# A change to a kernel

A Trainium2 kernel in raw Bass. Each change is traced through the code before it is run; then its result is given, and at the end why.

## The inputs

From the reference program:

~~~python
kernel_name = 'mk_adaln_attn_ffn_d1_seqx_r8_3fd736'
~~~

The reference program's inputs, by name, type and shape:

~~~text
x: float32 [4, 256, 256]
cond_2048: float32 [4, 256]
L0_cond_W_ih: float32 [256, 768]
L0_cond_W_hh: float32 [256, 768]
L0_cond_b_ih: float32 [768]
L0_cond_b_hh: float32 [768]
L0_attn_Wq: float32 [256, 2048]
L0_attn_bq: float32 [2048]
L0_attn_Wk: float32 [256, 2048]
L0_attn_bk: float32 [2048]
L0_attn_Wv: float32 [256, 2048]
L0_attn_bv: float32 [2048]
L0_attn_Wo: float32 [2048, 256]
L0_attn_bo: float32 [256]
L0_cond2_W_emb: float32 [256, 512]
L0_cond2_b_emb: float32 [512]
L0_cond2_g_norm: float32 [256]
L0_cond2_W_qkv: float32 [256, 768]
L0_cond2_g_q: float32 [16]
L0_cond2_g_k: float32 [16]
L0_cond2_W_out: float32 [256, 256]
L0_ffn_gate_w: float32 [16, 256]
L0_ffn_expert_gate_up: float32 [16, 352, 256]
L0_ffn_expert_down: float32 [16, 256, 176]
L0_ffn_shared_gate_up: float32 [1408, 256]
L0_ffn_shared_down: float32 [256, 704]
L0_ffn_shared_gate_vec: float32 [1, 256]
~~~

## The kernel

This version passes the check below. Parts that the changes do not touch are left out, as marked.

~~~python
from contextlib import ExitStack
import numpy as np
import concourse.bass as bass
from concourse import mybir
P = 128
F32 = mybir.dt.float32
F32R = mybir.dt.float32r
FP16 = mybir.dt.float16
ACT = mybir.ActivationFunctionType
ALU = mybir.AluOpType
AX = mybir.AxisListType
B, T, D = 4, 256, 256
J = D // P
NT = B * T
TILES = NT // P
HALF = 512
H2, DH2 = 16, 16
TC = T // P
E, TOPK, INTER, SHARED = 16, 4, 176, 704
HID = E * INTER + SHARED
NCH = -(-HID // P)
H1, DH1 = 16, 128
# ... lines 23 to 29 stand in the diff
class Count:
    def __init__(self, sem):
        self.sem, self.n = sem, 0
    def inc(self, instruction, by=1):
# ... lines 34 to 36 left out
def cut(place, shapes):
    views, start = [], 0
    for shape in shapes:
        n = int(np.prod(shape[1:]))
        view = place[:, start:start + n]
        views.append(view.rearrange("p (a n) -> p a n", a=shape[1]) if len(shape) == 3 else view)
        start += n
    return views
def ahead(nc, stack, tag, shapes, sems, place=None):
    tensors = cut(place, shapes.values()) if place is not None else [
        stack.enter_context(nc.sbuf_tensor(f"{n}_{tag}", s, F32)) for n, s in shapes.items()]
    held = dict(zip(shapes, tensors))
# ... lines 49 to 55 stand in the diff
        def sb(name, shape, dt=F32):
            return ctx.enter_context(nc.sbuf_tensor(name, shape, dt))
        def sem(name):
            return ctx.enter_context(nc.semaphore(name))
# ... lines 60 to 64 left out
        wk_part = raws[:, 0:H1 * J * P].bitcast(FP16).rearrange("p (w h n) -> p w h n", w=2, h=H1)
        wk = q_part[:, 1, H1 // 2:].rearrange("p h b r c -> p (h b r c)").bitcast(F32) \
            .rearrange("p (h n) -> p h n", h=H1)
        wk_big = sb("wk_big", [P, J * P])
# ... lines 69 to 73 left out
        q_raw = sb("q_raw", [P, 2, B * QB])
# ... lines 75 to 77 left out
        bias = sb("bias_rows", [P, 4 * D], FP16)
# ... lines 79 to 92 left out
        R, Z, N = [[ctx.enter_context(nc.psum_tensor(f"g{g}{i}", [P, HALF], F32))
                    for i in range(2)] for g in "rzn"]
        loaded = {n: sem(f"ld_{n}") for n in ("x0", "xT", "wih", "whh", "bias", "cond", "wq", "emb", "wk")}
        bias_zero, inputs_ready = sem("bias_zero"), sem("inputs_ready")
        bias_one = sem("bias_one")
        x_one, x_ready = sem("x_one"), sem("x_ready")
        inputs_one, w_one_ready, w_ready = sem("inputs_one"), sem("w_one_ready"), sem("w_ready")
        wq_one, wq_ready, q_hi, q_split = sem("wq_one"), sem("wq_ready"), sem("q_hi"), sem("q_split")
        cleared = sem("cleared")
        r_psum, z_psum = sem("r_psum"), sem("z_psum")
# ... lines 103 to 109 stand in the diff
        add, times = new_scan[:, 0:24], new_scan[:, 24:48]
        n_twice = add.rearrange("p (c k) -> p c k", k=3)[:, :, 0:2]
        zh_and_minus_z = new_scan[:, 2:48].rearrange("p (a k) -> p a k", a=2)[:, :, 0:22:3]
        def part(par, q):
# ... lines 114 to 150 left out
        def _(pe):
# ... lines 152 to 182 left out
            for t in range(T):
# ... lines 184 to 210 left out
                if EMB <= t < EMB + 4 * J:
                    c, j = (t - EMB) // J, (t - EMB) % J
                    if t == EMB:
                        pe.wait_ge(loaded["emb"], 48)
                        pe.wait_ge(loaded["cond"], 16)
# ... lines 216 to 219 left out
                if blk and k == 0:
                    pe.wait_ge(h_stored, t)
                if blk:
                    n_key = t - QB
# ... lines 224 to 230 stand in the diff
                        pe.wait_ge(k_lo, n_key - 1)
                    for j in range(J):
                        for w, g in ((1, 0), (0, 0), (0, 1)):
                            mm = pe.matmul(q_bank[1 - t % 2][:, B * QB:2 * B * QB]
                                           .rearrange("p (b t) -> p b t", b=B),
                                           wk_part[:, w, k, j * P:(j + 1) * P],
                                           gp[:, g, j, :, (blk - 1) * QB:blk * QB],
# ... lines 238 to 264 left out
        def _(act):
# ... lines 266 to 275 left out
            for t in range(T):
# ... lines 277 to 283 left out
                nc.scalar.activation(z_gate[:], z_sum[:], ACT.Sigmoid,
                                     scale=1.0 / GS).then_inc(z_ready, 1)
# ... lines 286 to 288 left out
                if t >= QB:
# ... lines 290 to 296 left out
                    nc.scalar.activation(k_made[:, group % 2, 0, place, :],
                                         q_bank[1 - t % 2][:, B * QB:2 * B * QB], ACT.Identity,
                                         bias=bk_scaled[:, k:k + 1]).then_inc(k_hi, 1)
                if query_of(t):
                    _, c = query_of(t)
                    m = queries.index(t)
                    act.wait_ge(q_psum, m + 1)
                    nc.scalar.activation(q_raw[:, m % 2, :], q_bank[t % 2][:, 0:B * QB],
                                         ACT.Identity, bias=wq[:, c, J * P:J * P + 1],
                                         scale=1.0 / GS).then_inc(q_read, 1)
                if t == 0:
                    act.wait_ge(loaded["xT"], 16)
                if t < B:
                    nc.scalar.activation(x_part[:, 0, :, t], xT[:, :, t], ACT.Copy,
                                         scale=HS).then_inc(x_one, 1)
                if t == B:
                    act.wait_ge(loaded["wq"], 16)
                if EMB + 4 * J <= t < EMB + 4 * J + 2:
                    act.wait_ge(emb_psum, 1)
# ... lines 316 to 321 stand in the diff
        @block.vector
        def _(dve):
            nc.vector.memset(const[:], HS).then_inc(inputs_ready, 1)
# ... lines 325 to 332 left out
            def rest(out, raw, scale, one):
                return nc.vector.scalar_tensor_tensor(out=out, in0=raw, scalar=scale, in1=one,
                                                      op0=ALU.mult, op1=ALU.subtract)
# ... lines 336 to 347 left out
            nc.vector.tensor_scalar(part(0, 0), first, HS, None, ALU.mult).then_inc(h_one, 1)
            nc.vector.tensor_scalar(state(0), first, HS, None, ALU.mult).then_inc(cleared, 1)
            dve.wait_ge(h_one, 1)
            dve.wait_ge(cleared, 7)
            nc.vector.tensor_tensor(part(0, 1), state(0), part(0, 0), ALU.subtract) \
                .then_inc(h_two, 1)
            dve.wait_ge(inputs_one, 2)
            rest(flat(wih_part[:, 1]), flat(wih[:]), WS, flat(wih_part[:, 0])).then_inc(inputs_ready, 1)
            dve.wait_ge(w_one_ready, 1)
            rest(flat(w_two[:]), flat(whh[:]), WS, flat(w_one[:])).then_inc(w_ready, 1)
            for t in range(T):
                bp, k, cur = t // QB % 2, t % QB, t % 2
                nxt = 1 - cur
                if B <= t - 1 < B + H1:
# ... lines 362 to 367 stand in the diff
                        .then_inc(x_ready, 1)
                if t == EMB + 4 * J + 6:
                    dve.wait_ge(emb_act, 4)
                    nc.vector.tensor_scalar(gain[:].rearrange("p j b -> p (j b)"),
                                            emb[:, 0:J, :].rearrange("p j b -> p (j b)"), 1.0, None,
                                            ALU.add).then_inc(gain_ready, 1)
                if t == EMB + 4 * J + 8:
                    dve.wait_ge(gain_ready, 1)
                    for j in range(J):
                        nc.vector.tensor_scalar(gain[:, j, :], gain[:, j, :], gnorm[:, j:j + 1], None,
                                                ALU.mult).then_inc(gain_ready, 1)
# ... lines 379 to 386 stand in the diff
                                        AX.X, ALU.add).then_inc(z_sum_ready, 1)
                dve.wait_ge(t_in, 2 * t + 2)
                nc.vector.tensor_tensor_scan(t_scan[:], r_scan[:], N[bp][:, k * 24:(k + 1) * 24], 0.0,
                                             ALU.mult, ALU.add).then_inc(t_ready, 1)
                dve.wait_ge(z_ready, t + 1)
                nc.vector.tensor_tensor(zh_and_minus_z, z_gate[:].unsqueeze(1).to_broadcast([P, 2, 8]),
                                        state_and_minus_one(cur), ALU.mult).then_inc(h_in, 1)
                dve.wait_ge(h_in, 2 * t + 2)
                nc.vector.tensor_tensor_scan(hq[:, nxt, 0, :], times, add, 0.0,
                                             ALU.mult, ALU.add).then_inc(h_one, 1)
                nc.vector.tensor_tensor_scan(H[:, nxt, :], times, add, 0.0,
                                             ALU.mult, ALU.add).then_inc(h_new, 1)
# ... lines 399 to 404 stand in the diff
                    dve.wait_ge(k_hi, n_key + 1)
                    nc.vector.scalar_tensor_tensor(
                        out=k_made[:, group % 2, 1, place, :], in0=q_bank[1 - t % 2][:, B * QB:2 * B * QB],
                        scalar=bk_scaled[:, k:k + 1], in1=k_made[:, group % 2, 0, place, :],
# ... lines 409 to 414 stand in the diff
                nxt = 1 - t % 2
# ... lines 416 to 438 stand in the diff
                    src = q_raw[:, m % 2, :].rearrange("p (b t) -> p b t", b=B)
                    pool.wait_ge(q_read, m + 1)
                    nc.gpsimd.tensor_copy(q_part[:, 0, h, :, :, c], src).then_inc(q_hi, 1)
                    pool.wait_ge(q_hi, m + 1)
                    nc.gpsimd.tensor_tensor(q_part[:, 1, h, :, :, c], src, q_part[:, 0, h, :, :, c],
                                            ALU.subtract).then_inc(q_split, 1)
# ... lines 445 to 453 stand in the diff
    sp.dma_start(a["mask"][:], dram["mask"]).then_inc(a["const_in"], 16)
    sp.dma_start(a["ident"][:], dram["ident"]).then_inc(a["const_in"], 16)
    for row in (0, 32):
        sp.dma_start(a["bo"][row:row + 1, :], dram["bo"]).then_inc(a["const_in"], 16)
    sp.wait_ge(free, 1)
    sp.dma_start(x1[:], dram["xr"]).then_inc(a["x_in"], 16)
def attention_block(nc, dram, held, wq, wq_part, gp, q_part, x1, adaln, k_made, k_kept, k_out, load_ahead):
    GS = 512.0
    scale = float(DH1) ** -0.5
    units = H1 * B
    pairs = H1 // 2
    W = 2 * J * P
    with ExitStack() as ctx:
        def sb(name, shape, dt=F32):
            return ctx.enter_context(nc.sbuf_tensor(name, shape, dt))
# ... lines 469 to 475 stand in the diff
        kh = sb("kh", [P, 2, 2, H1, B * QB], FP16)
        vh = sb("vh", [P, 2, 2, B, TC, 2 * DH1], FP16)
        logits = k_made[:].rearrange("p a q h n -> p (a q h n)").bitcast(F32)[:, 0:6 * P] \
            .rearrange("p (a n) -> p a n", a=2)
# ... lines 480 to 489 stand in the diff
        rinv = sb("rinv", [P, 2, TC])
        acc = [ctx.enter_context(nc.psum_tensor(f"acc{i}", [P, HALF], F32)) for i in range(B)]
        S = [ctx.enter_context(nc.psum_tensor(f"S{i}", [P, HALF], F32)) for i in range(2)]
        TB = ctx.enter_context(nc.psum_tensor("TB", [P, HALF], F32))
# ... lines 494 to 505 stand in the diff
            "s_psum", "least_ready", "exp_done", "rinv_ready", "p_ready"))
        t_psum, pT_hi, pT_ready = sem("t_psum"), sem("pT_hi"), sem("pT_ready")
# ... lines 508 to 521 stand in the diff
            h, b, _, _ = unit(u)
            return h + 1 if 0 <= u < units and b == 0 and h + 1 < H1 else None
        def value_group(u):
            i, pr = u % (2 * B), u // (2 * B)
            return (pr + 1, i // TC, i % TC) if 0 <= u < units and pr + 1 < pairs else None
        def values_to(pr, b, sc):
            return B + 2 * B * (pr - 1) + TC * b + sc + 1
        def values_of(pr, b):
# ... lines 530 to 535 stand in the diff
        raw_at = {"k": slice(0, W), "v": slice(W, 2 * W), "o": slice(2 * W, 3 * W)}
        raw_scale = {"k": KS, "v": VS, "o": OS}
        block = ctx.enter_context(nc.Block())
        @block.sync
        def _(sp):
            def load_keys(h):
                sp.dma_start(kh[:, h % 2, :, 0:H1 - 1, :], k_kept[h][:, :, 0:H1 - 1, :]).then_inc(k_in[h % 2], 16)
            sp.wait_ge(k_out[0], 16 * (T - QB) // KSET)
# ... lines 544 to 560 stand in the diff
        def _(pe):
            def keys(h, bank):
                m = 0
                for j in range(J):
# ... lines 565 to 571 stand in the diff
            def values(pr, b, sc, out):
                m = 0
                for j in range(J):
# ... lines 575 to 581 stand in the diff
            def first_group(b):
                for sc in range(TC):
                    mm = values(0, b, sc, first_values[b][:, sc * 2 * DH1:(sc + 1) * 2 * DH1])
                mm.then_inc(v_psum, 1)
# ... lines 586 to 603 left out
            def outputs(u):
                _, b, pr, e = unit(u)
                m = 0
                for sc in range(TC):
                    cols, src = ((slice(0, T), slice(0, T)), (slice(P, T), slice(T, 3 * P)))[sc]
                    for v, p in ((0, 0), (0, 1), (1, 0)):
                        mm = pe.matmul(OB[:, cols], vh[:, pr % 2, v, b, sc, e * DH1:(e + 1) * DH1],
                                       pT[:, u % 2, p, src], start=(m == 0), stop=(m == 5),
# ... lines 612 to 614 left out
            def projected(u):
                _, b, pr, e = unit(u)
                for tc in range(TC):
# ... lines 618 to 652 stand in the diff
                    if value_group(u - 2):
                        pe.wait_ge(v_ready, values_to(*value_group(u - 2)))
                    if key_group(u - 2):
# ... lines 656 to 676 left out
                if u == 1:
                    pe.wait_ge(bo_ready, 1)
                    for b in range(B):
                        for tc in range(TC):
                            pe.matmul(acc[b][:, tc * D:(tc + 1) * D], ones[:], bo_part[:], start=(tc == 0),
                                      stop=False, skip_group_check=True)
                if key_group(u):
                    h = key_group(u)
                    pe.wait_ge(least_ready, 2 * (u + 2))
# ... lines 686 to 691 stand in the diff
                    pe.wait_ge(w_split["v"], splits("v", pr))
                    values(pr, b, sc, S[(u + 1) % 2][:, 0:2 * DH1]).then_inc(v_psum, 1)
        @block.scalar
        def _(act):
            def key_hi(h, bank):
                act.wait_ge(k_psum, h + 1)
                if h and value_group(B * (h - 1)):
                    act.wait_ge(v_psum, values_to(*value_group(B * (h - 1))))
                nc.scalar.activation(kh[:, h % 2, 0, H1 - 1], last_keys(bank), ACT.Identity,
                                     bias=k_bias[:, h // 2 % 2, h % 2:h % 2 + 1]).then_inc(k_hi, 1)
            def first_value_hi(b):
                act.wait_ge(v_psum, b + 1)
                nc.scalar.activation(vh[:, 0, 0, b].rearrange("p s d -> p (s d)"), first_values[b][:],
                                     ACT.Copy, scale=PS / (VS * HS)).then_inc(v_hi, 1)
            def value_hi(pr, b, sc, bank):
                act.wait_ge(v_psum, values_to(pr, b, sc))
                nc.scalar.activation(vh[:, pr % 2, 0, b, sc], bank[:, 0:2 * DH1],
                                     ACT.Copy, scale=PS / (VS * HS)).then_inc(v_hi, 1)
            def exps(u):
                if u >= 2:
                    act.wait_ge(t_psum, u - 1)
                for tc in range(TC):
                    c = slice(tc * P, (2 * tc + 1) * P)
                    act.wait_ge(least_ready, 2 * u + tc + 1)
                    a = nc.scalar.activation(probs[:, u % 2, c], logits[:, u % 2, c], ACT.Exp,
# ... lines 717 to 734 stand in the diff
            first_value_hi(1)
            first_value_hi(2)
            first_value_hi(3)
            for u in range(units + 1):
# ... lines 739 to 744 stand in the diff
                    exps(u + 1)
                if u >= 1:
                    _, _, pr, e = unit(u - 1)
# ... lines 748 to 752 left out
                    nc.scalar.activation(oT[:, (u - 1) % 3, 0, :], OB[:, 0:T], ACT.Identity,
                                         bias=v_bias[:, pr % 2, e:e + 1]).then_inc(oT_hi, 1)
                if u < units:
                    act.wait_ge(t_psum, u + 1)
                    nc.scalar.activation(pT[:, u % 2, 0, :], TB[:, 0:3 * P], ACT.Copy,
                                         scale=PS).then_inc(pT_hi, 1)
                if h == H1 - 2:
                    act.wait_ge(adaln["w_in"], 16 * len(ADALN_LOADS))
                    nc.scalar.activation(w_hi[:, part_of(b)], wqkv[:, part_of(b)], ACT.Copy,
                                         scale=WQS).then_inc(w_hi_ready, 1)
            nc.scalar.activation(root[:], ones[0:1, 0:1], ACT.Sqrt)
        @block.vector
        def _(dve):
            def rest(out, src, scalar, one, op=ALU.mult):
                return nc.vector.scalar_tensor_tensor(out=out, in0=src, scalar=scalar, in1=one, op0=op,
                                                      op1=ALU.subtract)
# ... lines 769 to 772 left out
            def first_value_lo(b):
                at = [vh[:, 0, p, b].rearrange("p s d -> p (s d)") for p in range(2)]
                dve.wait_ge(v_hi, b + 1)
                rest(at[1], first_values[b][:], PS / (VS * HS), at[0]).then_inc(v_ready, 1)
            def value_lo(pr, b, sc, bank):
                dve.wait_ge(v_hi, values_to(pr, b, sc))
                rest(vh[:, pr % 2, 1, b, sc], bank[:, 0:2 * DH1], PS / (VS * HS),
                     vh[:, pr % 2, 0, b, sc]).then_inc(v_ready, 1)
            def maxima(u):
                dve.wait_ge(s_psum, u + 1)
                for tc in range(TC):
                    c = slice(tc * P, (2 * tc + 1) * P)
                    a = nc.vector.tensor_tensor_reduce(
                        out=logits[:, u % 2, c], in0=S[u % 2][:, c], in1=mask[:, c],
                        scale=-scale / (KS * HS), scalar=3.0e38, op0=ALU.add, op1=ALU.min,
                        accum_out=least[:, u % 2, tc:tc + 1])
                    a.then_inc(least_ready, 1)
# ... lines 790 to 805 stand in the diff
                if b == 0:
                    dve.wait_ge(x_in, 16)
                nc.vector.scalar_tensor_tensor(out=rows, in0=acc[b][:], scalar=1.0 / (OS * OS),
                                               in1=rows, op0=ALU.mult, op1=ALU.add).then_inc(x1_ready, 1)
                dve.wait_ge(x1_ready, b + 1)
                for i in range(TC * b, TC * (b + 1)):
                    nc.vector.tensor_tensor_reduce(out=squares[:, i % TC], in0=x1[:, i, :], in1=x1[:, i, :],
                                                   scale=1.0, scalar=0.0, op0=ALU.mult, op1=ALU.add,
# ... lines 814 to 834 stand in the diff
                dve.wait_ge(k_out[i], 16 * (T - QB) // KSET)
            maxima(0)
            first_value_lo(1)
# ... lines 838 to 845 stand in the diff
                    maxima(u + 1)
                if value_group(u - 1):
                    value_lo(*value_group(u - 1), S[u % 2])
                if key_group(u - 1):
                    key_lo(key_group(u - 1), S[u % 2])
                if u + 1 < units:
                    inverse(u + 1)
                if u >= 1:
                    _, _, pr, e = unit(u - 1)
                    dve.wait_ge(oT_hi, u)
                    rest(oT[:, (u - 1) % 3, 1, :], OB[:, 0:T], v_bias[:, pr % 2, e:e + 1],
                         oT[:, (u - 1) % 3, 0, :], ALU.add).then_inc(oT_ready, 1)
                if u < units:
                    dve.wait_ge(pT_hi, u + 1)
                    rest(pT[:, u % 2, 1, :], TB[:, 0:3 * P], PS, pT[:, u % 2, 0, :]).then_inc(pT_ready, 1)
                if h == H1 - 2:
                    dve.wait_ge(w_hi_ready, b + 1)
                    rest(w_lo[:, part_of(b)], wqkv[:, part_of(b)], WQS, w_hi[:, part_of(b)])
# ... lines 864 to 867 left out
        @block.gpsimd
        def _(pool):
            big_use = []
# ... lines 871 to 877 stand in the diff
                                            ALU.mult, ALU.add)
                if n == "o":
                    nc.gpsimd.tensor_scalar(v_bias[:, pp, :], raw[:, pp, 3 * W + 2:3 * W + 4], OS, 0.0,
                                            ALU.mult, ALU.add)
                if big_use:
                    pool.wait_ge(w_split[big_use[-1][0]], splits(*big_use[-1]))
                big_use.append((n, pr))
# ... lines 885 to 891 stand in the diff
                for tc in range(TC):
                    c = slice(tc * P, (2 * tc + 1) * P)
                    a = nc.gpsimd.tensor_scalar(probs[:, u % 2, c], probs[:, u % 2, c],
                                                rinv[:, u % 2, tc:tc + 1], 0.0, ALU.mult, ALU.add)
                a.then_inc(p_ready, 1)
            split("o", 0)
            split("v", 1)
            weights(0)
            for u in range(units):
# ... lines 901 to 906 stand in the diff
                    split("k", pr + 1)
                if e == 1 and b == 1 and pr + 1 < pairs:
                    if pr:
                        pool.wait_ge(op_done, 2 * B * pr)
                    split("o", pr + 1)
                if e == 1 and b == 2 and pr + 2 < pairs:
                    pool.wait_ge(v_psum, values_of(pr, B - 1))
                    split("v", pr + 2)
ADALN_LOADS = ("gqk", "wqkv", "wout", "ident")
WQS = 64.0
def adaln_buffers(nc, stack, place):
    held = ahead(nc, stack, "adaln", {
        "wqkv": [P, J, 3 * D], "gqk": [P, 2 * D], "wout": [P, J, D], "ident": [P, P]},
        ("w_in",), place)
    for name, shape, dt in (("emb", [P, 4, B], F32), ("gain", [P, J, B], F32), ("ss", [P, TILES], F32),
                            ("w_hi", [P, J, 3 * D], FP16), ("w_lo", [P, J, 3 * D], FP16)):
        held[name] = stack.enter_context(nc.sbuf_tensor(f"{name}_adaln", shape, dt))
# ... lines 924 to 927 left out
def adaln_block(nc, dram, held, x1, yT, load_ahead):
    eps, scale = 1e-6, float(DH2) ** -0.5
# ... lines 930 to 936 left out
    with ExitStack() as ctx:
        def sb(name, shape, dt=F32):
            return ctx.enter_context(nc.sbuf_tensor(name, shape, dt))
        def sem(name):
            return ctx.enter_context(nc.semaphore(name))
# ... lines 942 to 983 left out
        qk_psum, v_psum, v_done = (sem(n) for n in ("qk_psum2", "v_psum2", "v_done"))
        sq_ready, ss2_ready, rms2_ready, rstd2_ready, qk_ready = (sem(n) for n in (
            "sq_ready", "ss2_ready", "rms2_ready", "rstd2_ready", "qk_ready2"))
        kg_ready, q_hi, k_hi, q_lo, k_lo = (sem(n) for n in ("kg_ready", "q_hi", "k_hi", "q_lo", "k_lo"))
# ... lines 988 to 1011 left out
        uses, bank, place, before = [], {}, {}, {}
# ... lines 1013 to 1345 left out
            def rest(i):
                pool.wait_ge(xhi_ready, i + 1)
                nc.gpsimd.tensor_tensor(x_lo[:, :, tile_cols(i)], x32[:, i % 2],
                                        x_hi[:, :, tile_cols(i)], ALU.subtract).then_inc(xlo_ready, 1)
# ... lines 1350 to 1384 left out
def ffn_block(nc, dram, held, x1, yT, cw_rows, out):
    WS, YS, HS = 64.0, 16.0, 16.0
    GS = WS * YS
# ... lines 1388 to 1391 left out
    with ExitStack() as ctx:
        def sb(name, shape, dt=F32):
            return ctx.enter_context(nc.sbuf_tensor(name, shape, dt))
        def sem(name):
            return ctx.enter_context(nc.semaphore(name))
# ... lines 1397 to 1407 left out
        pr = sb("pr", [P, TILES, E + PAD])
# ... lines 1409 to 1420 left out
        acc = [ctx.enter_context(nc.psum_tensor(f"fa{i}", [P, HALF], F32)) for i in range(4)]
# ... lines 1422 to 1619 left out
        def _(pool):
            for c in range(NCH):
                par = c % 2
                pool.wait_ge(wf_in[par], 16 * (c // 2 + 1))
                for cols, free, written, ready in ((slice(0, 4 * P), u_psum, gu_written, gu_ready),
# ... lines 1625 to 1632 left out
                    nc.gpsimd.tensor_tensor(w_lo[:, par, cols], w_big[:, par, cols], w_hi[:, par, cols],
                                            ALU.subtract).then_inc(ready, 1)
def program(nc, dram, out):
    with ExitStack() as late:
        def sb(stack, name, shape, dt=F32):
            return stack.enter_context(nc.sbuf_tensor(name, shape, dt))
        stored = late.enter_context(nc.semaphore("stored"))
        x1 = sb(late, "x1", [P, TILES, D])
        shared = sb(late, "shared", [P, H1 * (J * P + 1)])
        wq = shared[:].rearrange("p (h n) -> p h n", h=H1)
        adaln = adaln_buffers(nc, late, shared)
        with ExitStack() as early:
            gp = sb(early, "gp", [P, 2, J, B, T], FP16)
            wq_part = sb(early, "wq_part", [P, 2, H1, J * P], FP16)
            q_part = sb(early, "q_part", [P, 2, H1, B, QB, H1], FP16)
            attn = attention_buffers(nc, early)
# ... lines 1649 to 1655 stand in the diff
        yT = sb(late, "yT", [P, J, NT])
        ffn = ffn_buffers(nc, late)
        ffn["stored"] = stored
        cw_rows = nc.dram_tensor("cw_rows", [E, NT], F32).ap()
        adaln_block(nc, dram, adaln, x1, yT, lambda sp: ffn_loads(sp, dram, ffn))
        ffn_block(nc, dram, ffn, x1, yT, cw_rows, out)
def laid_out(x, cond_2048, L0_cond_W_ih, L0_cond_W_hh, L0_cond_b_ih, L0_cond_b_hh, **w):
    def rows_in(a):
        return np.ascontiguousarray(a.reshape(J, P, -1).transpose(1, 0, 2))
    def cols(a):
# ... lines 1666 to 1714 left out
    dram = {n: nc.dram_tensor(f"in_{n}", a.shape, F32, kind="ExternalInput").ap()
            for n, a in arrays.items()}
# ... lines 1717 to 1720 left out
~~~

## The check

Each version is built for the chip and then run in the instruction-level simulator with its race detector on. The run must end, and the outputs must be finite and agree with the reference within bounds. A version can fail by a data race, a semaphore race, a deadlock, NaN or inf, wrong values, a read of memory that it has not written, or a refusal by the build. The simulator fills memory that was never written with NaN and refuses most reads of bytes that still belong to an earlier tile.

## Change 1, to the kernel above

~~~diff
--- before.py
+++ after.py
@@ -23,7 +23,7 @@
 QB = T // H1
 LATE = 2
 EMB = 6
-KSPLIT = 8
+FIRST = 40
 KSET = 8
 HS = 16.0
 KS, VS, OS, PS = 16.0, 16.0, 64.0, 8.0
@@ -49,7 +49,7 @@
     for name in sems:
         held[name] = stack.enter_context(nc.semaphore(f"{name}_{tag}"))
     return held
-def gru_block(nc, dram, wq, wq_part, gp, q_part, x1, adaln, k_made, k_kept, k_out, load_ahead):
+def gru_block(nc, dram, wq, wq_part, gp, q_part, x1, adaln, attn, k_made, k_kept, k_out, load_ahead):
     WS = 32.0
     GS = WS * HS
     with ExitStack() as ctx:
@@ -103,7 +103,10 @@
         z_sum_ready, z_ready = sem("z_sum_ready"), sem("z_ready")
         t_in, t_ready, h_in = sem("t_in"), sem("t_ready"), sem("h_in")
         q_psum, q_read = sem("q_psum"), sem("q_read")
-        wk_written, wk_ready, bk_ready = sem("wk_written"), sem("wk_ready"), sem("bk_ready")
+        wk_one, wk_written, wk_ready, wk_late, bk_ready = (sem(n) for n in (
+            "wk_one", "wk_written", "wk_ready", "wk_late", "bk_ready"))
+        first_written = sem("first_written")
+        bo_made = sem("bo_made")
         k_psum, k_hi, k_lo = sem("k_psum_g"), sem("k_hi_g"), sem("k_lo_g")
         emb_psum, emb_act, gain_ready = sem("emb_psum"), sem("emb_act"), sem("gain_ready")
         h_one, h_new, h_two, h_stored = sem("h_one"), sem("h_new"), sem("h_two"), sem("h_stored")
@@ -224,7 +227,7 @@
                     if t == QB + 1:
                         pe.wait_ge(emb_act, 4)
                     if t < 2 * QB:
-                        pe.wait_ge(wk_ready, k + 1)
+                        pe.wait_ge(*((wk_ready, k + 1) if k < H1 // 2 else (wk_late, k + 1 - H1 // 2)))
                     if queries_before(t):
                         pe.wait_ge(q_read, queries_before(t))
                     elif n_key >= 2:
@@ -316,6 +319,13 @@
                     for c in range(2 * (t - EMB - 4 * J), 2 * (t - EMB - 4 * J) + 2):
                         nc.scalar.activation(emb[:, c, :], q_bank[0][:, c * B:(c + 1) * B], ACT.Identity,
                                              bias=bemb[:, c:c + 1]).then_inc(emb_act, 1)
+                if 1 <= t < 1 + H1:
+                    if t == 1:
+                        act.wait_ge(loaded["wk"], 32)
+                        act.wait_ge(w_ready, 1)
+                        act.wait_ge(inputs_ready, 4)
+                    nc.scalar.activation(wk_part[:, 0, t - 1], wk[:, t - 1], ACT.Copy,
+                                         scale=KS).then_inc(wk_one, 1)
                 if B <= t < B + H1:
                     nc.scalar.activation(wq_part[:, 0, t - B], wq[:, t - B, 0:J * P], ACT.Copy,
                                          scale=WS).then_inc(wq_one, 1)
@@ -362,6 +372,10 @@
                     c = t - 1 - B
                     dve.wait_ge(wq_one, c + 1)
                     rest(wq_part[:, 1, c], wq[:, c, 0:J * P], WS, wq_part[:, 0, c]).then_inc(wq_ready, 1)
+                if B + H1 < t <= B + H1 + H1 // 2:
+                    h = t - 1 - B - H1 // 2
+                    dve.wait_ge(x_ready, B)
+                    rest(wk_part[:, 1, h], wk[:, h], KS, wk_part[:, 0, h]).then_inc(wk_late, 1)
                 if 1 <= t < 1 + B:
                     dve.wait_ge(x_one, t)
                     rest(x_part[:, 1, :, t - 1], xT[:, :, t - 1], HS, x_part[:, 0, :, t - 1]) \
@@ -379,8 +393,6 @@
                 if t == QB - 1:
                     dve.wait_ge(loaded["wk"], 32)
                     nc.vector.tensor_scalar(bk_scaled[:], bk[:], KS * HS, None, ALU.mult).then_inc(bk_ready, 1)
-                if t >= 2:
-                    dve.wait_ge(h_stored, t - 1)
                 dve.wait_ge(z_psum, t + 1)
                 nc.vector.tensor_reduce(z_sum[:], Z[bp][:, k * 16:(k + 1) * 16]
                                         .rearrange("p (m q) -> p m q", q=2),
@@ -399,6 +411,8 @@
                 dve.wait_ge(h_new, t + 1)
                 nc.vector.tensor_tensor(part(nxt, 1), state(nxt), part(nxt, 0), ALU.subtract) \
                     .then_inc(h_two, 1)
+                if t:
+                    dve.wait_ge(h_stored, t)
                 if t >= QB:
                     n_key = t - QB
                     group, place = n_key // KSET, n_key % KSET
@@ -409,6 +423,40 @@
                         op0=ALU.add, op1=ALU.subtract).then_inc(k_lo, 1)
         @block.gpsimd
         def _(pool):
+            def first_weights(i):
+                n, k = i // 5, i % 5
+                scale, raw = (KS, VS)[n], attn["raw"][:, 0, n * 2 * J * P:(n + 1) * 2 * J * P]
+                half = slice((k - 1) // 2 * J * P, ((k - 1) // 2 + 1) * J * P)
+                if i:
+                    pool.wait_ge(first_written, i)
+                if k == 0:
+                    nc.gpsimd.tensor_scalar(attn["w_first"][:, n, 0], raw, scale, 0.0, ALU.mult, ALU.add) \
+                        .then_inc(first_written, 1)
+                elif k % 2:
+                    nc.gpsimd.tensor_scalar(wk_big[:], raw[:, half], scale, 0.0, ALU.mult, ALU.add) \
+                        .then_inc(first_written, 1)
+                else:
+                    nc.gpsimd.tensor_tensor(attn["w_first"][:, n, 1, half], wk_big[:],
+                                            attn["w_first"][:, n, 0, half], ALU.subtract).then_inc(first_written, 1)
+            def bo_first_part():
+                bo_part = attn["bo_part"]
+                pool.wait_ge(attn["const_in"], 64)
+                nc.gpsimd.memset(attn["ones"][:], OS).then_inc(bo_made, 1)
+                nc.gpsimd.memset(bo_part[:], 0.0).then_inc(bo_made, 1)
+                for n, row in enumerate((0, 32)):
+                    pool.wait_ge(bo_made, 2 + n)
+                    nc.gpsimd.tensor_scalar(bo_part[row:row + 1, :], attn["bo"][row:row + 1, :], OS, 0.0,
+                                            ALU.mult, ALU.add).then_inc(bo_made, 1)
+                pool.wait_ge(bo_made, 4)
+            def bo_second_part():
+                bo_part = attn["bo_part"]
+                pool.wait_ge(first_written, 10)
+                nc.gpsimd.tensor_scalar(wk_big[32:33, :], attn["bo"][32:33, :], OS, 0.0,
+                                        ALU.mult, ALU.add).then_inc(bo_made, 1)
+                pool.wait_ge(bo_made, 5)
+                nc.gpsimd.tensor_tensor(bo_part[32:33, :], wk_big[32:33, :], bo_part[32:33, :],
+                                        ALU.subtract).then_inc(attn["bo_ready"], 1)
+                pool.wait_ge(attn["bo_ready"], 1)
             nc.gpsimd.memset(bias_raw[:], 0.0).then_inc(bias_zero, 1)
             nc.gpsimd.memset(bias[:], 0.0).then_inc(bias_zero, 1)
             for t in range(T):
@@ -416,23 +464,30 @@
                 pool.wait_ge(h_two, t + 2)
                 nc.gpsimd.tensor_copy(gp[:, :, :, :, t].rearrange("p q j b -> p q (j b)"),
                                       hq[:, nxt, :, 2::3]).then_inc(h_stored, 1)
-                if KSPLIT <= t < KSPLIT + H1:
-                    h = t - KSPLIT
+                if t % 2 == 0 and 2 <= t < 2 + H1:
+                    h = t // 2 - 1
                     if h == 0:
                         pool.wait_ge(loaded["wk"], 32)
-                        pool.wait_ge(w_ready, 1)
-                        pool.wait_ge(inputs_ready, 4)
-                        pool.wait_ge(x_ready, B)
                     else:
                         pool.wait_ge(wk_ready, h)
-                    nc.gpsimd.tensor_scalar(wk_part[:, 0, h], wk[:, h], KS, 0.0, ALU.mult, ALU.add)
                     nc.gpsimd.tensor_scalar(wk_big[:], wk[:, h], KS, 0.0, ALU.mult, ALU.add) \
                         .then_inc(wk_written, 1)
+                    pool.wait_ge(wk_one, h + 1)
                     pool.wait_ge(wk_written, h + 1)
                     nc.gpsimd.tensor_tensor(wk_part[:, 1, h], wk_big[:], wk_part[:, 0, h],
                                             ALU.subtract).then_inc(wk_ready, 1)
-                if t == KSPLIT + H1:
-                    pool.wait_ge(wk_ready, H1)
+                if t == FIRST:
+                    pool.wait_ge(wk_ready, H1 // 2)
+                    pool.wait_ge(wk_late, H1 // 2)
+                    pool.wait_ge(attn["raw_in0"], 16)
+                if t % 2 == 0 and 0 <= (t - FIRST) // 2 < 10:
+                    first_weights((t - FIRST) // 2)
+                if t in (FIRST + 20, FIRST + 22):
+                    pool.wait_ge(h_stored, t + 1)
+                if t == FIRST + 20:
+                    bo_first_part()
+                if t == FIRST + 22:
+                    bo_second_part()
                 if query_of(t):
                     h, c = query_of(t)
                     m = queries.index(t)
@@ -445,9 +500,12 @@
 PAIR = 3 * 2 * J * P + 4
 PARTS = ("k", "v", "o")
 def attention_buffers(nc, stack):
-    return ahead(nc, stack, "attn", {
+    held = ahead(nc, stack, "attn", {
         "mask": [P, 3 * P], "ident": [P, P], "bo": [33, D], "raw": [P, 2, PAIR]},
-        ("const_in", "x_in", "raw_in0", "raw_in1"))
+        ("const_in", "x_in", "raw_in0", "raw_in1", "bo_ready"))
+    for name, shape in (("w_first", [P, 2, 2, 2 * J * P]), ("bo_part", [33, D]), ("ones", [33, P])):
+        held[name] = stack.enter_context(nc.sbuf_tensor(f"{name}_attn", shape, FP16))
+    return held
 def attention_loads(sp, dram, a, x1, free):
     for pp in range(2):
         sp.dma_start(a["raw"][:, pp], dram["pairs"][pp]).then_inc(a[f"raw_in{pp}"], 16)
@@ -469,7 +527,9 @@
         def sem(name):
             return ctx.enter_context(nc.semaphore(name))
         mask, ident, bo, raw = held["mask"], held["ident"], held["bo"], held["raw"]
-        w_part = {n: sb(f"w{n}_part", [P, 2, 2, W], FP16) for n in PARTS}
+        w_first, bo_part, ones, bo_ready = (held[n] for n in ("w_first", "bo_part", "ones", "bo_ready"))
+        w_odd = sb("w_odd", [P, 2, 2, W], FP16)
+        wo_part = sb("wo_part", [P, 2, 2, W], FP16)
         big = sb("w_big_a", [P, W])
         k_bias = sb("k_bias", [P, 2, 2])
         v_bias = sb("v_bias", [P, 2, 2])
@@ -480,10 +540,8 @@
         probs = sb("probs", [P, 2, 3 * P])
         pT = sb("pT_a", [P, 2, 2, 3 * P], FP16)
         oT = sb("oT_a", [P, 3, 2, T], FP16)
-        q_raw = sb("q_raw_a", [P, H1 + LATE, B * QB])
-        bo_part = sb("bo_part", [33, D], FP16)
-        ones = sb("ones", [33, P], FP16)
-        squares = q_raw[:].rearrange("p c n -> p (c n)")[:, 0:TC * D].rearrange("p (t d) -> p t d", t=TC)
+        q_raw = sb("q_raw_a", [P, 2, B * QB])
+        squares = sb("squares", [P, TC, D])
         root = sb("root", [1, 1])
         least = sb("least", [P, 2, TC])
         rsum = sb("rsum", [P, 2, TC])
@@ -494,12 +552,9 @@
         OB = ctx.enter_context(nc.psum_tensor("OB", [P, HALF], F32))
         const_in, x_in = held["const_in"], held["x_in"]
         raw_in = (held["raw_in0"], held["raw_in1"])
-        q_psum, q_read, q_hi, q_split = (sem(n) for n in ("q_psum_a", "q_read_a", "q_hi_a", "q_split_a"))
-        bo_made, bo_ready = sem("bo_made"), sem("bo_ready")
+        q_read, q_hi, q_split = (sem(n) for n in ("q_read_a", "q_hi_a", "q_split_a"))
         w_written = sem("w_written_a")
         w_split = {n: sem(f"w{n}_split") for n in PARTS}
-        first_hi, first_split = sem("w_first_hi"), sem("w_first_split")
-        FIRST = {"k": 1, "v": 2}
         k_psum, k_hi, k_ready = sem("k_psum"), sem("k_hi"), sem("k_ready")
         v_psum, v_hi, v_ready = sem("v_psum"), sem("v_hi"), sem("v_ready")
         s_psum, least_ready, exp_done, rinv_ready, p_ready = (sem(n) for n in (
@@ -508,14 +563,18 @@
         o_psum, oT_hi, oT_ready, op_done = (sem(n) for n in ("o_psum", "oT_hi", "oT_ready", "op_done"))
         x1_ready = sem("x1_ready")
         k_in = (sem("k_in0"), sem("k_in1"))
+        first_bias = sem("first_bias")
         w_hi_ready = sem("w_hi_ready")
         wqkv, w_hi, w_lo = (adaln[n][:].rearrange("p j n -> p (j n)") for n in ("wqkv", "w_hi", "w_lo"))
         def part_of(b):
             return slice(b * J * 3 * D // B, (b + 1) * J * 3 * D // B)
-        left = H1 + LATE
-        left_sets = [(H1 - 1, range(0, H1 // 2)), (H1 - 1, range(H1 // 2, H1)),
-                     (H1 - 2, range(H1 - LATE, H1))]
-        set_start = [0, H1 // 2, H1]
+        left = [(H1 - 2, c) for c in range(H1 - LATE, H1)] + [(H1 - 1, c) for c in range(H1)]
+        def left_query(u):
+            return (u - 3) // 2 if u >= 3 and u % 2 and (u - 3) // 2 < len(left) else None
+        def w_part(n, pr, q):
+            if n == "o":
+                return wo_part[:, pr % 2, q]
+            return (w_odd if pr % 2 else w_first)[:, ("k", "v").index(n), q]
         def unit(u):
             return u // B, u % B, u // B // 2, u // B % 2
         def key_group(u):
@@ -530,6 +589,8 @@
             return b + 1 if pr == 0 else values_to(pr, b, TC - 1)
         def last_keys(bank):
             return bank[:, HALF - B * QB:HALF]
+        def query(bank):
+            return bank[:, 2 * DH1:2 * DH1 + B * QB]
         def splits(n, pr):
             return pr + (n == "o")
         first_keys, first_values = S[1], (OB, acc[3], TB, acc[2])
@@ -544,17 +605,16 @@
             load_keys(0)
             load_keys(1)
             sp.wait_ge(k_out[1], 16 * (T - QB) // KSET)
-            sp.wait_ge(q_read, left)
-            load_ahead(sp)
             for h in range(2, H1):
                 if h % 2 == 0 and h // 2 + 1 < pairs:
                     pr = h // 2 + 1
                     for n in PARTS:
                         if splits(n, pr - 2):
                             sp.wait_ge(w_split[n], splits(n, pr - 2))
-                        else:
-                            sp.wait_ge(first_split, FIRST[n])
                     sp.dma_start(raw[:, pr % 2], dram["pairs"][pr]).then_inc(raw_in[pr % 2], 16)
+                if h == H1 - 4:
+                    sp.wait_ge(q_read, len(left))
+                    load_ahead(sp)
                 sp.wait_ge(s_psum, B * (h - 1))
                 load_keys(h)
         @block.tensor
@@ -565,7 +625,7 @@
                     rows = slice((h % 2 * J + j) * P, (h % 2 * J + j + 1) * P)
                     for w, g in ((0, 0), (0, 1), (1, 0)):
                         mm = pe.matmul(last_keys(bank).rearrange("p (b t) -> p b t", b=B),
-                                       w_part["k"][:, h // 2 % 2, w, rows], gp[:, g, j, :, T - QB:T],
+                                       w_part("k", h // 2, w)[:, rows], gp[:, g, j, :, T - QB:T],
                                        start=(m == 0), stop=(m == 3 * J - 1))
                         m += 1
                 mm.then_inc(k_psum, 1)
@@ -575,7 +635,7 @@
                     cols = slice(j * 2 * DH1, (j + 1) * 2 * DH1)
                     for g, w in ((0, 0), (0, 1), (1, 0)):
                         mm = pe.matmul(out, gp[:, g, j, b, sc * P:(sc + 1) * P],
-                                       w_part["v"][:, pr % 2, w, cols],
+                                       w_part("v", pr, w)[:, cols],
                                        start=(m == 0), stop=(m == 3 * J - 1))
                         m += 1
                 return mm
@@ -618,35 +678,30 @@
                     for o, w in ((0, 0), (0, 1), (1, 0)):
                         mm = pe.matmul(acc[b][:, tc * D:(tc + 1) * D],
                                        oT[:, u % 3, o, tc * P:(tc + 1) * P],
-                                       w_part["o"][:, pr % 2, w, e * D:(e + 1) * D],
+                                       w_part("o", pr, w)[:, e * D:(e + 1) * D],
                                        start=False, stop=False, skip_group_check=True)
                 mm.then_inc(op_done, 1)
-            for n, (h, columns) in enumerate(left_sets):
-                for at, c in enumerate(columns):
-                    out = acc[n][:, at * B * QB:(at + 1) * B * QB].rearrange("p (b t) -> p b t", b=B)
-                    for j in range(J):
-                        for w, g in ((1, 0), (0, 0), (0, 1)):
-                            mm = pe.matmul(out, wq_part[:, w, c, j * P:(j + 1) * P],
-                                           gp[:, g, j, :, h * QB:(h + 1) * QB],
-                                           start=(j == 0 and w == 1), stop=(j == J - 1 and g == 1))
-                mm.then_inc(q_psum, 1)
-            pe.wait_ge(first_split, FIRST["k"])
+            def late_query(n, bank):
+                h, c = left[n]
+                for j in range(J):
+                    for w, g in ((1, 0), (0, 0), (0, 1)):
+                        pe.matmul(query(bank).rearrange("p (b t) -> p b t", b=B),
+                                  wq_part[:, w, c, j * P:(j + 1) * P], gp[:, g, j, :, h * QB:(h + 1) * QB],
+                                  start=(j == 0 and w == 1), stop=(j == J - 1 and g == 1))
             keys(0, first_keys)
-            pe.wait_ge(first_split, FIRST["v"])
             first_group(0)
             pe.wait_ge(k_ready, 1)
             pe.wait_ge(k_in[0], 16)
             scores(0)
             first_group(1)
             first_group(2)
-            pe.wait_ge(q_read, left)
             first_group(3)
             pe.wait_ge(const_in, 64)
             for u in range(units + 3):
                 if u + 1 < units:
                     h, b, _, _ = unit(u + 1)
                     if u + 1 == B * (H1 - 2):
-                        pe.wait_ge(q_split, len(left_sets))
+                        pe.wait_ge(q_split, len(left))
                     if b == 0:
                         pe.wait_ge(k_in[h % 2], 16 * (h // 2 + 1))
                         pe.wait_ge(k_ready, h + 1)
@@ -686,6 +741,9 @@
                     if h // 2:
                         pe.wait_ge(w_split["k"], splits("k", h // 2))
                     keys(h, S[(u + 1) % 2])
+                if left_query(u) is not None:
+                    pe.wait_ge(least_ready, 2 * (u + 2))
+                    late_query(left_query(u), S[(u + 1) % 2])
                 if value_group(u):
                     pr, b, sc = value_group(u)
                     pe.wait_ge(least_ready, 2 * (u + 2))
@@ -717,18 +775,15 @@
                                              bias=least[:, u % 2, tc:tc + 1], scale=-1.0,
                                              accum_out=rsum[:, u % 2, tc:tc + 1])
                 a.then_inc(exp_done, 1)
-            act.wait_ge(raw_in[0], 16)
-            for n in ("k", "v"):
-                nc.scalar.activation(w_part[n][:, 0, 0], raw[:, 0, raw_at[n]], ACT.Copy,
-                                     scale=raw_scale[n]).then_inc(first_hi, 1)
-            for n, (h, columns) in enumerate(left_sets):
-                act.wait_ge(q_psum, n + 1)
-                for at, c in enumerate(columns):
-                    nc.scalar.activation(q_raw[:, set_start[n] + at, :],
-                                         acc[n][:, at * B * QB:(at + 1) * B * QB], ACT.Identity,
-                                         bias=wq[:, c, J * P:J * P + 1],
-                                         scale=1.0 / GS).then_inc(q_read, 1)
-            act.wait_ge(first_split, FIRST["k"])
+            def late_query_read(u, bank):
+                n = left_query(u)
+                act.wait_ge(v_psum, values_to(*value_group(u)))
+                if n >= 2:
+                    act.wait_ge(q_split, n - 1)
+                c = left[n][1]
+                nc.scalar.activation(q_raw[:, n % 2, :], query(bank), ACT.Identity,
+                                     bias=wq[:, c, J * P:J * P + 1], scale=1.0 / GS).then_inc(q_read, 1)
+            act.wait_ge(first_bias, 1)
             key_hi(0, first_keys)
             first_value_hi(0)
             exps(0)
@@ -739,6 +794,8 @@
                 h, b, _, _ = unit(u)
                 if key_group(u - 1):
                     key_hi(key_group(u - 1), S[u % 2])
+                if left_query(u - 1) is not None:
+                    late_query_read(u - 1, S[u % 2])
                 if value_group(u - 1):
                     value_hi(*value_group(u - 1), S[u % 2])
                 if u + 1 < units:
@@ -790,16 +847,6 @@
             def inverse(u):
                 dve.wait_ge(exp_done, u + 1)
                 nc.vector.reciprocal(rinv[:, u % 2, :], rsum[:, u % 2, :]).then_inc(rinv_ready, 1)
-            def left_queries(n):
-                h, columns = left_sets[n]
-                count = len(columns)
-                src = q_raw[:, set_start[n]:set_start[n] + count, :].rearrange("p c (b t) -> p c (b t)", b=B)
-                at = [q_part[:, q, h].rearrange("p b r c -> p c (b r)")[:, columns[0]:columns[0] + count, :]
-                      for q in range(2)]
-                dve.wait_ge(q_read, set_start[n] + count)
-                nc.vector.tensor_copy(at[0], src).then_inc(q_hi, 1)
-                dve.wait_ge(q_hi, n + 1)
-                nc.vector.tensor_tensor(at[1], src, at[0], ALU.subtract).then_inc(q_split, 1)
             def finished(b):
                 rows = x1[:, TC * b:TC * (b + 1), :].rearrange("p a d -> p (a d)")
                 dve.wait_ge(op_done, units - B + b + 1)
@@ -814,21 +861,7 @@
                                                    accum_out=adaln["ss"][:, i:i + 1])
             dve.wait_ge(raw_in[0], 16)
             nc.vector.tensor_scalar(k_bias[:, 0, :], raw[:, 0, 3 * W:3 * W + 2], KS * HS, None,
-                                    ALU.mult)
-            for n in ("k", "v"):
-                dve.wait_ge(first_hi, FIRST[n])
-                rest(w_part[n][:, 0, 1], raw[:, 0, raw_at[n]], raw_scale[n],
-                     w_part[n][:, 0, 0]).then_inc(first_split, 1)
-            nc.vector.memset(ones[:], OS).then_inc(bo_made, 1)
-            nc.vector.memset(bo_part[:], 0.0).then_inc(bo_made, 1)
-            dve.wait_ge(const_in, 64)
-            dve.wait_ge(bo_made, 2)
-            for row in (0, 32):
-                nc.vector.tensor_scalar(bo_part[row:row + 1, :], bo[row:row + 1, :], OS, None,
-                                        ALU.mult).then_inc(bo_made, 1)
-            dve.wait_ge(bo_made, 4)
-            rest(bo_part[32:33, :], bo[32:33, :], OS, bo_part[32:33, :]).then_inc(bo_ready, 1)
-            left_queries(0)
+                                    ALU.mult).then_inc(first_bias, 1)
             key_lo(0, first_keys)
             first_value_lo(0)
             for i in range(2):
@@ -838,8 +871,6 @@
             inverse(0)
             first_value_lo(2)
             first_value_lo(3)
-            left_queries(1)
-            left_queries(2)
             for u in range(units + 1):
                 h, b, _, _ = unit(u)
                 if u + 1 < units:
@@ -871,7 +902,7 @@
             def split(n, pr):
                 pp = pr % 2
                 pool.wait_ge(raw_in[pp], 16 * (pr // 2 + 1))
-                nc.gpsimd.tensor_scalar(w_part[n][:, pp, 0], raw[:, pp, raw_at[n]], raw_scale[n], 0.0,
+                nc.gpsimd.tensor_scalar(w_part(n, pr, 0), raw[:, pp, raw_at[n]], raw_scale[n], 0.0,
                                         ALU.mult, ALU.add)
                 if n == "k":
                     nc.gpsimd.tensor_scalar(k_bias[:, pp, :], raw[:, pp, 3 * W:3 * W + 2], KS * HS, 0.0,
@@ -885,7 +916,7 @@
                 nc.gpsimd.tensor_scalar(big[:], raw[:, pp, raw_at[n]], raw_scale[n], 0.0,
                                         ALU.mult, ALU.add).then_inc(w_written, 1)
                 pool.wait_ge(w_written, len(big_use))
-                nc.gpsimd.tensor_tensor(w_part[n][:, pp, 1], big[:], w_part[n][:, pp, 0],
+                nc.gpsimd.tensor_tensor(w_part(n, pr, 1), big[:], w_part(n, pr, 0),
                                         ALU.subtract).then_inc(w_split[n], 1)
             def weights(u):
                 pool.wait_ge(rinv_ready, u + 1)
@@ -901,6 +932,15 @@
                 _, b, pr, e = unit(u)
                 if u + 1 < units:
                     weights(u + 1)
+                if left_query(u - 1) is not None:
+                    n = left_query(u - 1)
+                    h, c = left[n]
+                    src = q_raw[:, n % 2, :].rearrange("p (b t) -> p b t", b=B)
+                    pool.wait_ge(q_read, n + 1)
+                    nc.gpsimd.tensor_copy(q_part[:, 0, h, :, :, c], src).then_inc(q_hi, 1)
+                    pool.wait_ge(q_hi, n + 1)
+                    nc.gpsimd.tensor_tensor(q_part[:, 1, h, :, :, c], src, q_part[:, 0, h, :, :, c],
+                                            ALU.subtract).then_inc(q_split, 1)
                 if e == 0 and b == 0 and pr + 1 < pairs:
                     if pr:
                         pool.wait_ge(k_ready, 2 * pr)
@@ -1649,7 +1689,7 @@
             k_made = sb(early, "k_made", [P, 2, 2, KSET, B * QB], FP16)
             k_kept = nc.dram_tensor("k_kept", [H1, P, 2, H1, B * QB], FP16).ap()
             k_out = [early.enter_context(nc.semaphore(f"k_out{i}")) for i in range(2)]
-            gru_block(nc, dram, wq, wq_part, gp, q_part, x1, adaln, k_made, k_kept, k_out,
+            gru_block(nc, dram, wq, wq_part, gp, q_part, x1, adaln, attn, k_made, k_kept, k_out,
                       lambda sp, free: attention_loads(sp, dram, attn, x1, free))
             attention_block(nc, dram, attn, wq, wq_part, gp, q_part, x1, adaln, k_made, k_kept, k_out,
                             lambda sp: adaln_loads(sp, dram, adaln))
~~~

### Trace

1. Hunks in order.
   - `KSPLIT` goes, `FIRST = 40` comes, and `gru_block` takes `attn`.
   - New semaphores: `wk_one`, `wk_late`, `first_written`, `bo_made`.
   - PE waits `wk_ready` or `wk_late` by `k`.
   - ACT writes `wk_part[:, 0, t-1]` for t=1..16.
   - DVE writes `wk_part[:, 1, h]` for late heads. Its `h_stored` wait moves to the end of the iteration.
   - Pool takes half the key heads, then builds `w_first`, `bo_part` and `ones`.
   - `attention_buffers` holds those three.
   - In attention, `w_part` becomes a function, `q_raw` has two slots and `squares` has its own space.
   - `first_split`, `first_hi`, `q_psum` and the left sets go; `late_query` comes in with `first_bias`.
   - Sync drops the `first_split` waits and moves the `q_read` wait and `load_ahead` to h=12.

2. Key weight split. Pool at t=2,4,..,16 gives h=0..7, so `wk_ready` reaches 8. DVE at t=21..28 gives h = t-13 = 8..15, so `wk_late` reaches 8. PE at t=16..23 needs `wk_ready` 1..8, and at t=24..31 needs `wk_late` 1..8. Each producer iteration comes earlier than its use. Pool waits `wk_one, h+1`, which ACT gives at t=h+1. DVE has no direct `wk_one` wait, but at t=20 it waits `wq_one` 16. That activation is at ACT t=19, behind the last key one at t=16, and the Trainium skill's PSUM page calls the ScalarE queue strict FIFO. Closed.

3. Do the new ACT writes destroy `xT` before t=3? `wk_part` w=0 covers floats 0..2047 of `raws`. ACT waits `w_ready` and `inputs_ready` 4, and only the second half of w=1, from float 3072, waits `x_ready`. The layout of `raws` is left out, but wih plus whh at 1536 floats each make exactly 3072, which fits the split. No fault is printed.

4. `h_stored`. At t=2, `hq[:, 1]` is rewritten; its copy at t=0 raises `h_stored` to 1, and DVE waited for 1 at the end of t=1. In general the wait for t at the end of trip t equals the old wait at the head of trip t+1. At t=255 it needs 255, which Pool gives at t=254. The moved wait is equivalent.

5. First weights. i=0..9 run at t=40..58. k=0 writes the whole high part; k=1,2 use columns 0:256 and k=3,4 use 256:512 through `wk_big` (256 wide). Each step waits `first_written, i`. Raw columns 0:512 and 512:1024 match `raw_at`. `wk_late` 8 comes from DVE t=28. Where Sync issues `raw_in0` is left out; the raw loads precede `free` in `attention_loads`. At t=60 and 62 the bias steps count 2, 3, 4, then 5, each waited before its dependent. All of it is SBUF, legal for Pool.

6. Late queries. `query(bank)` is columns 256:320 and `last_keys` is 448:512. Queries fall on u=3,5,..,37, n=0..17, while key groups fall on multiples of 4. PE waits `least_ready, 2(u+2)`, so the scores in that bank have been read. ACT waits the `v_psum` of the value group issued after the query. Its read precedes `value_hi` on the same queue, whose `v_hi` leads to `v_ready`, which PE awaits before reusing the bank. `q_raw` slot n%2 waits `q_split, n-1`. PE needs 18 at u+1=56, and Pool ends at u=38. Sound.

7. Sync's moved load. At h=12 it waits `q_read` 18, so the bias columns of `wq` have been read by then, and the PE reads of `wq_part` are in another tensor. `s_psum` needs at most 4*10 before that, reachable. Closed.

8. The removed block also carried waits: `else: sp.wait_ge(first_split, FIRST[n])`. What protects `raw[:, 0]` now? At h=2 Sync has pr=2 and writes all of `raw[:, 0]`. `splits("k", 0)` is 0 and `splits("v", 0)` is 0, so neither waits; `splits("o", 0)` is 1, so only `w_split["o"] >= 1` holds. Pool's first-weight reads of k and v lie in the earlier block, before this one starts.

9. Remaining readers of `raw[:, 0]` in this block are Pool's `split("o", 0)`, covered by that wait, and DVE's `nc.vector.tensor_scalar(k_bias[:, 0, :], raw[:, 0, 3 * W:3 * W + 2], ...)`, now `.then_inc(first_bias, 1)`. With `PAIR = 3W + 4`, columns 1536:1538 lie inside the DMA's destination.

10. Is there an indirect edge from that DVE read to the DMA? Sync's waits before the load are `k_out[0]`, `k_out[1]` (gru stores) and `w_split["o"]`. The `s_psum` wait of h=2 stands after the load; no earlier trip exists, and `q_read` has moved to h=12. `split("o", 0)` is Pool's first call. It waits `raw_in[0]` 16, has empty `big_use`, then waits only its own `w_written` 1. Nothing on Pool waits for DVE. `first_bias` is awaited only by ACT. In the old text `first_split` 1 and 2 came from DVE instructions after the bias read, and those waits made the edge. It is gone.

11. Slot 1 by contrast: pr=3 at h=4 waits k 1, v 1 and o 2, all Pool splits of pair 1, whose `k_bias[:, 1]` read is on Pool. By then `s_psum` 4 has also been waited. Only the load of pair 2 is bare.

12. Weighing. Everything else traced closes. The DMA into `raw[:, 0]` and the DVE bias read of columns 1536:1538 touch the same bytes with no path between them. In time DVE probably reads first, so values would come out right, but a detector working by ordering should report the pair. The remaining doubt is whether it weighs order or actual overlap, with small doubt over hidden lines. A data race is expected.

Verdict before the run: it fails with a data race (chance of passing: 17 in 100).

### Result

The version failed with a data race.

~~~text
RaceCondition: Single-core race (core 0)
WRITE(raw_attn) without proper synchronization with prior op READ(raw_attn) which is DVE instruction #1825, but this WRITE is only synchronized with DVE instructions through #1824. The current op is SDMA packets on HWDGE queue of SP (qSPDynamicHW) engines 0,1,2,3,4,5,6,7,8,9,10,11,12,13,14,15 (#82 on engine 0).
Prior Instruction I-23508 : DVE TensorScalarPtr wait:S[raw_in0_attn]>=16 out=[dt.float32@k_bias_set:[[4, 128], [1, 2]]] in=[dt.float32@raw_attn_set+1536:[[3080, 128], [1, 2]], 256] op0=AluOpType.mult reverse0=False op1=AluOpType.bypass reverse1=False apply_transpose=False is_tensor_scalar_addr=False is_scalar_tensor_tensor=False is_tensor_tensor_scan=False negate_second_output=False  update:S[first_bias]++1
Current Instruction I-19980 :  SP DMACopy wait:S[wo_split]>=1 out=[dt.float32@raw_attn_set:[[3080, 128], [1, 1540]]] in=[dt.float32@in_pairs_set+394240:[[1540, 128], [1, 1540]]] queue=qSPDynamicHW mode=Copy oob_is_err=True cce_op=AluOpType.bypass single_packet=False ant_dge_precooked=True  update:S[raw_in0_attn]+=16
~~~

## Trying a fix

Step 10 found it. I-19980 is Sync's DMA of pair 2 into `raw[:, 0]`, waiting only on `wo_split`; I-23508, DVE #1825, reads columns 1536:1538. The detector sees DVE only through #1824. Sync needs a wait for `first_bias` 1, which that read raises.

~~~diff
--- before.py
+++ after.py
@@ -606,4 +606,5 @@
             load_keys(1)
             sp.wait_ge(k_out[1], 16 * (T - QB) // KSET)
+            sp.wait_ge(first_bias, 1)
             for h in range(2, H1):
                 if h % 2 == 0 and h // 2 + 1 < pairs:
~~~

`first_bias` rises when the DVE read completes, so the wait orders that read before every raw load in the loop. No deadlock follows: the read waits only for `raw_in[0]`, which the earlier block's load supplies. The later loads of slot 0 inherit the order. The remaining risk is a second fault in the late queries, the moved `load_ahead` or the new space total, hidden by this early stop; the traced waits make that unlikely. Chance of passing: 88 in 100.

The patched version passed the check.

The run confirms that this one wait removes the reported race and that no other access fails the check; it was not run on a chip. The patch cures the fault and gives up no printed overlap, since the h = 2 reload is the first DMA after the wait. The forecast's "the new space total, hidden by this early stop" is false: the failing version had already been built before it was simulated, and the patch adds no buffer.

## Why change 1 failed

The rule that decides is the check's own: a write needs an ordering path from each earlier read of the same bytes. The Trainium skill's architecture page likewise calls unsynced concurrent access a real hazard. Before the change DVE raised `first_split` after the bias read, and Sync waited for 1 and 2 of it. Whether a chip would be harmed is unclear: DVE needs only `raw_in[0]` while the DMA follows a whole Pool split, so DVE likely reads first.

The trace in hindsight. The verdict before the run was right, by the real cause. Step 8 found the bare reload, step 9 the overlapping bias columns, and step 10 decided it; its conclusion stands, though its "Nothing on Pool waits for DVE" holds only up to the end of `split("v", 1)`: `weights(0)`, which follows, waits `rinv_ready`, which DVE raises. Step 3 leaned on the unseen layout of `raws`, and step 5 on the unseen placement of the raw loads in the earlier block. The result settles the doubt in step 12: the detector reports missing order. The patched version's pass, with one wait added, also supports the finding that no other new access fails the check.

To carry over. When a change moves work out of a block and deletes the semaphore that a buffer's reload waited on, list every remaining reader of that buffer, small bias columns included, and find an ordering path from each one to the reload.
